# A change to a kernel

A Trainium2 kernel in Tile. Each change is traced through the code before it is run; then its result is given, and at the end why.

## The kernel

This version passes the check below.

~~~python
import math
from contextlib import ExitStack
import concourse.bass as bass
import concourse.tile as tile
from concourse import mybir
from concourse.masks import make_identity
from concourse._compat import with_exitstack
F32 = mybir.dt.float32
AF = mybir.ActivationFunctionType
OP = mybir.AluOpType
P = 128
NEG = -9000000000000000.0
TINY = 1.1754944e-38
GROUP = 4
@with_exitstack
def gnn_stack_kernel(ctx: ExitStack, tc: tile.TileContext, t: dict, out: bass.AP):
    nc = tc.nc
    x_in, adj_in = t["x"], t["adj"]
    B, N, D = x_in.shape
    NB, DB = N // P, D // P
    assert NB == 2 and DB == 2
    H0, H1 = 4, 8
    HD0, HD1 = D // H0, D // H1
    HID = t["L2_gnn_W1"].shape[1]
    HB = HID // P
    const = ctx.enter_context(tc.tile_pool(name="const", bufs=1))
    io = ctx.enter_context(tc.tile_pool(name="io", bufs=GROUP))
    work = ctx.enter_context(tc.tile_pool(name="work", bufs=GROUP))
    big = ctx.enter_context(tc.tile_pool(name="big", bufs=GROUP))
    head = ctx.enter_context(tc.tile_pool(name="head", bufs=3))
    small = ctx.enter_context(tc.tile_pool(name="small", bufs=2 * GROUP))
    psum = ctx.enter_context(tc.tile_pool(name="psum", bufs=6, space=bass.MemoryType.PSUM))
    psum_av = ctx.enter_context(tc.tile_pool(name="psum_av", bufs=2, space=bass.MemoryType.PSUM))
    def load_graph(b):
        x = io.tile([P, NB, D], F32, tag="x", name="x")
        adj = io.tile([P, NB, N], F32, tag="adj", name="adj")
        nc.sync.dma_start(x, x_in[b].rearrange("(n p) d -> p n d", p=P))
        nc.sync.dma_start(adj, adj_in[b].rearrange("(n p) m -> p n m", p=P))
        return x, adj
    loaded = {b: load_graph(b) for b in range(min(GROUP, B))}
    ident = const.tile([P, P], F32, name="ident")
    make_identity(nc, ident)
    ones = const.tile([P, 1], F32, name="ones")
    nc.vector.memset(ones, 1.0)
    pick = const.tile([P, H0, H0], F32, name="pick")
    nc.gpsimd.memset(pick, 0.0)
    for h in range(H0):
        nc.gpsimd.memset(pick[:, h, h:h + 1], 1.0)
    mhalf = const.tile([P, 8], F32, name="mhalf")
    nc.vector.memset(mhalf, -0.5)
    def weight(name):
        rows, cols = t[name].shape
        w = const.tile([P, rows // P, cols], F32, name=name)
        nc.scalar.dma_start(w, t[name].rearrange("(k p) f -> p k f", p=P))
        return w
    def row(ap, name):
        r = const.tile([P, ap.shape[0]], F32, name=name)
        nc.scalar.dma_start(r, bass.AP(tensor=ap.tensor, offset=ap.offset, ap=[[0, P], [1, ap.shape[0]]]))
        return r
    def column(ap, name):
        c = const.tile([P, ap.shape[0] // P], F32, name=name)
        nc.scalar.dma_start(c, ap.rearrange("(k p) -> p k", p=P))
        return c
    w0_q, w0_k, w0_l = weight("L0_gnn_W_q"), weight("L0_gnn_W_k"), weight("L0_gnn_W_lin")
    b0_l = row(t["L0_gnn_b_lin"], "b0_l")
    g0, b0 = row(t["L0_gnn_ln_g"], "g0"), row(t["L0_gnn_ln_b"], "b0")
    w1_q, w1_k, w1_v, w1_o = (weight(f"L1_gnn_W{c}") for c in "qkvo")
    b1_q, b1_k = column(t["L1_gnn_bq"], "b1_q"), column(t["L1_gnn_bk"], "b1_k")
    b1_v, b1_o = row(t["L1_gnn_bv"], "b1_v"), row(t["L1_gnn_bo"], "b1_o")
    w2_1, w2_2 = weight("L2_gnn_W1"), weight("L2_gnn_W2")
    b2_1, r2 = column(t["L2_gnn_b1"], "b2_1"), column(t["L2_gnn_rms_weight"], "r2")
    b2_2 = row(t["L2_gnn_b2"], "b2_2")
    eps2 = row(t["L2_gnn_epsilon"], "eps2")
    g3, b3 = row(t["L3_gnn_gamma"], "g3"), row(t["L3_gnn_beta"], "b3")
    a3 = row(t["L3_gnn_a"].rearrange("a one -> (a one)"), "a3")
    eps_id = const.tile([P, P], F32, name="eps_id")
    nc.vector.tensor_scalar(eps_id, ident, eps2[:, 0:1], None, op0=OP.mult)
    w3 = const.tile([P, DB, D + 1], F32, name="w3")
    nc.scalar.dma_start(w3[:, :, :D], t["L3_gnn_W"].rearrange("(k p) f -> p k f", p=P))
    w3_a2 = const.tile([P, DB, P], F32, name="w3_a2")
    scratch = const.tile([P, D], F32, name="scratch")
    wa = const.tile([P, DB], F32, name="wa")
    for k in range(DB):
        nc.vector.scalar_tensor_tensor(scratch, w3[:, k, :D], 1.0, a3[:, :D], op0=OP.mult, op1=OP.mult,
                                       accum_out=w3[:, k, D:])
        nc.vector.scalar_tensor_tensor(scratch, w3[:, k, :D], 1.0, a3[:, D:], op0=OP.mult, op1=OP.mult,
                                       accum_out=wa[:, k:k + 1])
        nc.vector.tensor_copy(w3_a2[:, k, :], wa[:, k:k + 1].to_broadcast([P, P]))
    def bank():
        return psum.tile([P, 512], F32, tag="ps", name="ps")
    def blocks(ps, n=2):
        return ps.rearrange("p (n c) -> p n c", n=n)
    def transposed(src):
        ps = blocks(bank())
        for j in range(2):
            for i in range(2):
                nc.tensor.transpose(ps[:, j, i * P:(i + 1) * P], src[:, i, j * P:(j + 1) * P], ident)
        return ps
    def copied(ps, name, pool=work):
        dst = pool.tile([P, 2, 2 * P], F32, tag=name, name=name)
        nc.scalar.copy(dst, ps)
        return dst
    def feature_major(w, xT):
        ps = blocks(bank())
        for o in range(2):
            for k in range(DB):
                nc.tensor.matmul(ps[:, o, :], w[:, k, o * P:(o + 1) * P], xT[:, k, :],
                                 start=(k == 0), stop=(k == DB - 1))
        return ps
    def token_major(xT, w):
        kb = xT.shape[1]
        ps = blocks(bank())
        for n in range(NB):
            for k in range(kb):
                nc.tensor.matmul(ps[:, n, :], xT[:, k, n * P:(n + 1) * P], w[:, k, :],
                                 start=(k == 0), stop=(k == kb - 1))
        return ps
    def row_b(r):
        return r[:, None, :].to_broadcast([P, NB, D])
    def stats(src):
        mv = small.tile([P, NB, 2], F32, tag="mv", name="mv")
        for n in range(NB):
            st = small.tile([P, 6], F32, tag="st", name="st")
            nc.vector.bn_stats(st, src[:, n, :])
            nc.vector.bn_aggr(mv[:, n, :], st)
        rs = small.tile([P, NB], F32, tag="rs", name="rs")
        nc.gpsimd.tensor_scalar(rs, mv[:, :, 1], 1e-5, None, op0=OP.add)
        nc.gpsimd.tensor_tensor(rs, rs, mhalf[:, :NB], OP.pow)
        return mv, rs
    def normed(src, pool, name):
        mv, rs = stats(src)
        dst = pool.tile([P, NB, D], F32, tag=name, name=name)
        for n in range(NB):
            nc.vector.tensor_scalar(dst[:, n, :], src[:, n, :], mv[:, n, 0:1], rs[:, n:n + 1],
                                    op0=OP.subtract, op1=OP.mult)
        return dst
    def plus_row(x, r):
        xb = work.tile([P, NB, D], F32, tag="xb", name="xb")
        nc.gpsimd.tensor_tensor(xb, x, row_b(r), OP.add)
        return xb
    def softmax(logits, negmask, scale):
        s = head.tile([P, NB, N], F32, tag="s", name="s")
        low = small.tile([P, NB], F32, tag="low", name="low")
        for n in range(NB):
            nc.vector.tensor_tensor_reduce(out=s[:, n, :], in0=logits[:, n, :], in1=negmask[:, n, :],
                                           scale=-scale, scalar=3.0e38, op0=OP.add, op1=OP.min,
                                           accum_out=low[:, n:n + 1])
        e = head.tile([P, NB, N], F32, tag="e", name="e")
        r = small.tile([P, NB], F32, tag="r", name="r")
        for n in range(NB):
            nc.scalar.activation(e[:, n, :], s[:, n, :], AF.Exp, bias=low[:, n:n + 1], scale=-1.0,
                                 accum_out=r[:, n:n + 1])
        nc.vector.reciprocal(r, r)
        return e, r
    def graph(b):
        x, adj = loaded.pop(b)
        xT = copied(transposed(x), "xT")
        adjT = copied(transposed(adj), "adjT")
        negmask = work.tile([P, NB, N], F32, tag="negmask", name="negmask")
        nc.vector.tensor_scalar(negmask, adj, 0.0, NEG, op0=OP.is_le, op1=OP.mult)
        yield
        qk = []
        for w, name in ((w0_q, "qT"), (w0_k, "kT")):
            ps = feature_major(w, xT)
            low = head.tile([P, 2, N], F32, tag="lrelu", name="lrelu", bufs=2)
            nc.scalar.activation(low, ps, AF.Copy, scale=0.01)
            y = work.tile([P, 2, N], F32, tag=name, name=name)
            nc.vector.tensor_tensor(y, ps, low, OP.max)
            qk.append(y)
        qT, kT = qk
        ps = token_major(xT, w0_l)
        v = work.tile([P, NB, D], F32, tag="v", name="v0")
        nc.vector.tensor_tensor(v, ps, row_b(b0_l), OP.add)
        nc.vector.scalar_tensor_tensor(v, v, 0.01, v, op0=OP.mult, op1=OP.max)
        xb = plus_row(x, b0)
        yield
        att = big.tile([P, H0, NB, N], F32, tag="big", name="att")
        for hp in range(H0 // 2):
            pss = [blocks(bank()) for _ in range(2)]
            for m in range(NB):
                for i in range(2):
                    s = slice(i * HD0, (i + 1) * HD0)
                    nc.tensor.matmul(pss[i][:, m, :], kT[s, hp, m * P:(m + 1) * P], qT[s, hp, :],
                                     start=True, stop=True)
            for i in range(2):
                h = 2 * hp + i
                nc.scalar.activation(att[:, h], pss[i], AF.Sigmoid, scale=HD0 ** -0.5)
                nc.vector.tensor_tensor(att[:, h], att[:, h], adjT, OP.mult)
        yield
        ps = bank()[:H0, :N]
        for h in range(H0):
            for m in range(NB):
                nc.tensor.matmul(ps, pick[:, h, :], att[:, h, m, :], start=(h + m == 0),
                                 stop=(h + m == H0 + NB - 2))
        deg = small.tile([H0, N], F32, tag="deg", name="deg", bufs=2)
        nc.scalar.copy(deg, ps)
        yield
        ps = bank()[:, :NB * H0].rearrange("p (n h) -> p n h", n=NB)
        for n in range(NB):
            nc.tensor.transpose(ps[:, n, :], deg[:, n * P:(n + 1) * P], ident[:H0, :H0])
        dp = small.tile([P, NB, H0], F32, tag="dp", name="dp")
        nc.vector.tensor_scalar(dp, ps, TINY, None, op0=OP.max)
        nc.gpsimd.tensor_tensor(dp, dp, mhalf[:, :NB * H0].rearrange("p (n h) -> p n h", n=NB), OP.pow)
        dis = small.tile([P, NB, H0], F32, tag="dis", name="dis")
        nc.vector.scalar_tensor_tensor(dis, ps, 0.0, dp, op0=OP.is_gt, op1=OP.mult)
        dis_b = dis.rearrange("p n h -> p (n h)")[:, :, None].to_broadcast([P, NB * H0, HD0])
        nc.vector.tensor_tensor(v.rearrange("p n (h d) -> p (n h) d", h=H0),
                                v.rearrange("p n (h d) -> p (n h) d", h=H0), dis_b, OP.mult)
        yield
        ps = blocks(bank())
        for h in range(H0):
            r0 = h % 2 * HD0
            for m in range(NB):
                nc.tensor.matmul(ps[r0:r0 + HD0, h // 2, :], v[:, m, h * HD0:(h + 1) * HD0], att[:, h, m, :],
                                 start=(m == 0), stop=(m == NB - 1))
        ps = transposed(copied(ps, "xT"))
        y = work.tile([P, NB, D], F32, tag="y", name="y")
        nc.vector.tensor_tensor(y.rearrange("p n (h d) -> p (n h) d", h=H0),
                                ps.rearrange("p n (h d) -> p (n h) d", h=H0), dis_b, OP.mult)
        mv, rs = stats(y)
        for n in range(NB):
            nc.vector.scalar_tensor_tensor(y[:, n, :], y[:, n, :], mv[:, n, 0:1], g0,
                                           op0=OP.subtract, op1=OP.mult)
            nc.vector.scalar_tensor_tensor(y[:, n, :], y[:, n, :], rs[:, n:n + 1], xb[:, n, :],
                                           op0=OP.mult, op1=OP.add)
        x = normed(y, work, "x1")
        yield
        xT = copied(transposed(x), "xT")
        xb = plus_row(x, b1_o)
        yield
        qk = []
        for w, c, name in ((w1_q, b1_q, "qT"), (w1_k, b1_k, "kT")):
            ps = feature_major(w, xT)
            y = work.tile([P, 2, N], F32, tag=name, name=name)
            nc.vector.tensor_tensor(y, ps, c[:, :, None].to_broadcast([P, 2, N]), OP.add)
            qk.append(y)
        qT, kT = qk
        ps = token_major(xT, w1_v)
        v = work.tile([P, NB, D], F32, tag="v", name="v1")
        nc.vector.tensor_tensor(v, ps, row_b(b1_v), OP.add)
        yield
        av = blocks(psum_av.tile([P, 512], F32, tag="av", name="av"))
        for hq in range(H1 // 4):
            pss = [blocks(bank()) for _ in range(4)]
            for n in range(NB):
                for i in range(4):
                    s = slice(i * HD1, (i + 1) * HD1)
                    nc.tensor.matmul(pss[i][:, n, :], qT[s, hq, n * P:(n + 1) * P], kT[s, hq, :],
                                     start=True, stop=True)
            for i in range(4):
                h = 4 * hq + i
                e, r = softmax(pss[i], negmask, HD1 ** -0.5)
                for n in range(NB):
                    nc.vector.tensor_scalar(e[:, n, :], e[:, n, :], r[:, n:n + 1], None, op0=OP.mult)
                eT = copied(transposed(e), "eT", head)
                for m in range(NB):
                    nc.tensor.matmul(av[i * HD1:(i + 1) * HD1, hq, :], v[:, m, h * HD1:(h + 1) * HD1],
                                     eT[:, m, :], start=(m == 0), stop=(m == NB - 1))
        yT = copied(av, "xT")
        yield
        ps = token_major(yT, w1_o)
        y = work.tile([P, NB, D], F32, tag="y", name="y")
        nc.vector.tensor_tensor(y, ps, xb, OP.add)
        x = normed(y, work, "x1")
        for n in range(NB):
            d = adjT[:, n, n * P:(n + 1) * P]
            nc.gpsimd.tensor_tensor(d, d, eps_id, OP.add)
        yield
        ps = blocks(bank())
        for k in range(DB):
            for m in range(NB):
                nc.tensor.matmul(ps[:, k, :], x[:, m, k * P:(k + 1) * P], adjT[:, m, :],
                                 start=(m == 0), stop=(m == NB - 1))
        aggT = copied(ps, "xT")
        xb = plus_row(x, b2_2)
        yield
        hT = big.tile([P, HB, N], F32, tag="big", name="hT")
        sums = [bank() for _ in range(NB)]
        for j in range(0, HB, 2):
            ps = blocks(bank())
            for i in range(2):
                for k in range(DB):
                    nc.tensor.matmul(ps[:, i, :], w2_1[:, k, (j + i) * P:(j + i + 1) * P], aggT[:, k, :],
                                     start=(k == 0), stop=(k == DB - 1))
            nc.vector.tensor_tensor(hT[:, j:j + 2, :], ps,
                                    b2_1[:, j:j + 2, None].to_broadcast([P, 2, N]), OP.add)
            sq = head.tile([P, 2, N], F32, tag="sq", name="sq")
            nc.scalar.activation(sq, hT[:, j:j + 2, :], AF.Square)
            for i in range(2):
                for n in range(NB):
                    nc.tensor.matmul(sums[n][:, 0:1], sq[:, i, n * P:(n + 1) * P], ones,
                                     start=(j + i == 0), stop=(j + i == HB - 1))
        rs = small.tile([P, NB], F32, tag="rs", name="rs")
        for n in range(NB):
            nc.vector.tensor_scalar(rs[:, n:n + 1], sums[n][:, 0:1], 1.0 / HID, 1e-6,
                                    op0=OP.mult, op1=OP.add)
        nc.gpsimd.tensor_tensor(rs, rs, mhalf[:, :NB], OP.pow)
        yield
        ps = bank()
        for n in range(NB):
            nc.tensor.transpose(ps[:, n * P:(n + 1) * P], rs[:, n:n + 1].to_broadcast([P, P]), ident)
        for j in range(HB):
            nc.vector.scalar_tensor_tensor(hT[:, j, :], hT[:, j, :], r2[:, j:j + 1], ps[:, :N],
                                           op0=OP.mult, op1=OP.mult)
            if j % 4 == 3:
                nc.scalar.activation(hT[:, j - 3:j + 1, :], hT[:, j - 3:j + 1, :], AF.Silu)
        yield
        ps = token_major(hT, w2_2)
        y = work.tile([P, NB, D], F32, tag="y", name="y")
        nc.vector.tensor_tensor(y, ps, xb, OP.add)
        x = normed(y, work, "x1")
        yield
        xT = copied(transposed(x), "xT")
        v = work.tile([P, NB, D], F32, tag="v", name="v3")
        s1 = small.tile([P, NB], F32, tag="s1", name="s1")
        for n in range(NB):
            ps = bank()[:, :D + 1]
            for k in range(DB):
                nc.tensor.matmul(ps, xT[:, k, n * P:(n + 1) * P], w3[:, k, :],
                                 start=(k == 0), stop=(k == DB - 1))
            nc.scalar.copy(v[:, n, :], ps[:, :D])
            nc.scalar.copy(s1[:, n:n + 1], ps[:, D:])
        yield
        ps = bank()[:, :N]
        for k in range(DB):
            nc.tensor.matmul(ps, w3_a2[:, k, :], xT[:, k, :], start=(k == 0), stop=(k == DB - 1))
        e = work.tile([P, NB, N], F32, tag="qT", name="e3")
        for n in range(NB):
            nc.vector.tensor_scalar(e[:, n, :], ps, s1[:, n:n + 1], None, op0=OP.add)
        nc.vector.scalar_tensor_tensor(e, e, 0.2, e, op0=OP.mult, op1=OP.max)
        e, r = softmax(e, negmask, 1.0)
        eT = copied(transposed(e), "eT", head)
        yield
        ps = token_major(eT, v)
        y = work.tile([P, NB, D], F32, tag="y", name="y")
        for n in range(NB):
            nc.vector.tensor_scalar(y[:, n, :], ps[:, n, :], r[:, n:n + 1], None, op0=OP.mult)
        mv, rs = stats(y)
        for n in range(NB):
            nc.vector.scalar_tensor_tensor(y[:, n, :], y[:, n, :], mv[:, n, 0:1], g3,
                                           op0=OP.subtract, op1=OP.mult)
            nc.vector.scalar_tensor_tensor(y[:, n, :], y[:, n, :], rs[:, n:n + 1], b3,
                                           op0=OP.mult, op1=OP.add)
        yield
        nc.scalar.activation(y, y, AF.Gelu)
        nc.vector.tensor_tensor(y, y, x, OP.add)
        o = normed(y, head, "o")
        nc.sync.dma_start(out[b].rearrange("(n p) d -> p n d", p=P), o)
    for b0_ in range(0, B, GROUP):
        running = [graph(b) for b in range(b0_, min(b0_ + GROUP, B))]
        step = 0
        while running:
            for g in list(running):
                if next(g, running) is running:
                    running.remove(g)
            if step == 3:
                for b in range(b0_ + GROUP, min(b0_ + 2 * GROUP, B)):
                    loaded[b] = load_graph(b)
            step += 1
_INS = [
    "x", "adj",
    "L0_gnn_W_lin", "L0_gnn_b_lin", "L0_gnn_W_q", "L0_gnn_W_k", "L0_gnn_ln_g", "L0_gnn_ln_b",
    "L1_gnn_Wq", "L1_gnn_bq", "L1_gnn_Wk", "L1_gnn_bk", "L1_gnn_Wv", "L1_gnn_bv", "L1_gnn_Wo", "L1_gnn_bo",
    "L2_gnn_epsilon", "L2_gnn_W1", "L2_gnn_b1", "L2_gnn_rms_weight", "L2_gnn_W2", "L2_gnn_b2",
    "L3_gnn_W", "L3_gnn_a", "L3_gnn_gamma", "L3_gnn_beta",
]
def kernel(**inputs):
    import numpy as np
    import concourse.bacc as bacc
    from concourse.bass_utils import run_bass_kernel_spmd
    nc = bacc.Bacc("TRN2", target_bir_lowering=False, num_devices=1)
    arrays, t = {}, {}
    for name in _INS:
        a = np.ascontiguousarray(inputs[name])
        if a.ndim == 0:
            a = a.reshape(1)
        arrays[f"in_{name}"] = a
        t[name] = nc.dram_tensor(f"in_{name}", a.shape, mybir.dt.from_np(a.dtype), kind="ExternalInput").ap()
    out = nc.dram_tensor("out_0", arrays["in_x"].shape, F32, kind="ExternalOutput").ap()
    with tile.TileContext(nc) as tc:
        gnn_stack_kernel(tc, t, out)
    return run_bass_kernel_spmd(nc, [arrays], core_ids=[0]).results[0]["out_0"]
~~~

## The check

Each version is built for the chip and then run in the instruction-level simulator with its race detector on. The run must end, and the outputs must be finite and agree with the reference within bounds. A version can fail by a data race, a semaphore race, a deadlock, NaN or inf, wrong values, a read of memory that it has not written, or a refusal by the build. The simulator fills memory that was never written with NaN and refuses most reads of bytes that still belong to an earlier tile. Tile gives a tile its slot at its first write; tiles of one tag take their slots in the order in which the code first writes them, while other ready work may be reordered; a deadlock over slots is found when the kernel is built. The race detector takes semaphore waits and drains, with what follows from them, as order. Queue order serves between TensorE's matmuls and transposes, except in the row-tile case below; on another engine it does not order a compute instruction's write after an earlier compute instruction's read, whatever the distance. It also counts as data races, when nothing orders them, two engines on one PSUM bank and 32-partition quadrant, reads included; two matmuls from different row tiles of one tiling mode into one bank and quadrant; and two Pool instructions in which different Q7 cores both read or both write the same 16 partitions, the cores being counted from each operand's start partition. A wait on an engine's compute instruction covers its earlier compute instructions. Most reads of SBUF or PSUM bytes last written under another tensor's name are refused, padding included.

## Change 1, to the kernel above

~~~diff
--- before.py
+++ after.py
@@ -11,11 +11,11 @@
 P = 128
 NEG = -9000000000000000.0
 TINY = 1.1754944e-38
-GROUP = 4
+PAIR = 2
 @with_exitstack
 def gnn_stack_kernel(ctx: ExitStack, tc: tile.TileContext, t: dict, out: bass.AP):
     nc = tc.nc
-    x_in, adj_in = t["x"], t["adj"]
+    x_in, xT_in, adj_in, adjT_in = t["x"], t["xT"], t["adj"], t["adjT"]
     B, N, D = x_in.shape
     NB, DB = N // P, D // P
     assert NB == 2 and DB == 2
@@ -24,28 +24,33 @@
     HID = t["L2_gnn_W1"].shape[1]
     HB = HID // P
     const = ctx.enter_context(tc.tile_pool(name="const", bufs=1))
-    io = ctx.enter_context(tc.tile_pool(name="io", bufs=GROUP))
-    work = ctx.enter_context(tc.tile_pool(name="work", bufs=GROUP))
-    big = ctx.enter_context(tc.tile_pool(name="big", bufs=GROUP))
-    head = ctx.enter_context(tc.tile_pool(name="head", bufs=3))
-    small = ctx.enter_context(tc.tile_pool(name="small", bufs=2 * GROUP))
-    psum = ctx.enter_context(tc.tile_pool(name="psum", bufs=6, space=bass.MemoryType.PSUM))
-    psum_av = ctx.enter_context(tc.tile_pool(name="psum_av", bufs=2, space=bass.MemoryType.PSUM))
+    io = ctx.enter_context(tc.tile_pool(name="io", bufs=3))
+    long = ctx.enter_context(tc.tile_pool(name="long", bufs=7))
+    work = ctx.enter_context(tc.tile_pool(name="work", bufs=3))
+    big = ctx.enter_context(tc.tile_pool(name="big", bufs=3))
+    head = ctx.enter_context(tc.tile_pool(name="head", bufs=4))
+    small = ctx.enter_context(tc.tile_pool(name="small", bufs=8))
+    psum = ctx.enter_context(tc.tile_pool(name="psum", bufs=7, space=bass.MemoryType.PSUM))
+    psum_av = ctx.enter_context(tc.tile_pool(name="psum_av", bufs=1, space=bass.MemoryType.PSUM))
+    loaded = {}
     def load_graph(b):
+        if b >= B or b in loaded:
+            return
         x = io.tile([P, NB, D], F32, tag="x", name="x")
-        adj = io.tile([P, NB, N], F32, tag="adj", name="adj")
-        nc.sync.dma_start(x, x_in[b].rearrange("(n p) d -> p n d", p=P))
-        nc.sync.dma_start(adj, adj_in[b].rearrange("(n p) m -> p n m", p=P))
-        return x, adj
-    loaded = {b: load_graph(b) for b in range(min(GROUP, B))}
+        xT = io.tile([P, DB, N], F32, tag="x0T", name="x0T")
+        adj = long.tile([P, NB, N], F32, tag="adj", name="adj")
+        adjT = long.tile([P, NB, N], F32, tag="adjT", name="adjT")
+        for dst, src in ((xT, xT_in), (adjT, adjT_in), (x, x_in), (adj, adj_in)):
+            nc.sync.dma_start(dst, src[b].rearrange("(n p) d -> p n d", p=P))
+        loaded[b] = x, xT, adj, adjT
+    for b in range(PAIR):
+        load_graph(b)
     ident = const.tile([P, P], F32, name="ident")
     make_identity(nc, ident)
-    ones = const.tile([P, 1], F32, name="ones")
+    ones = const.tile([P, 32], F32, name="ones")
     nc.vector.memset(ones, 1.0)
-    pick = const.tile([P, H0, H0], F32, name="pick")
-    nc.gpsimd.memset(pick, 0.0)
-    for h in range(H0):
-        nc.gpsimd.memset(pick[:, h, h:h + 1], 1.0)
+    mean_of = const.tile([P, 1], F32, name="mean_of")
+    nc.vector.memset(mean_of, 1.0 / (32 * HID))
     mhalf = const.tile([P, 8], F32, name="mhalf")
     nc.vector.memset(mhalf, -0.5)
     def weight(name):
@@ -65,8 +70,8 @@
     b0_l = row(t["L0_gnn_b_lin"], "b0_l")
     g0, b0 = row(t["L0_gnn_ln_g"], "g0"), row(t["L0_gnn_ln_b"], "b0")
     w1_q, w1_k, w1_v, w1_o = (weight(f"L1_gnn_W{c}") for c in "qkvo")
-    b1_q, b1_k = column(t["L1_gnn_bq"], "b1_q"), column(t["L1_gnn_bk"], "b1_k")
-    b1_v, b1_o = row(t["L1_gnn_bv"], "b1_v"), row(t["L1_gnn_bo"], "b1_o")
+    b1_q, b1_v = column(t["L1_gnn_bq"], "b1_q"), column(t["L1_gnn_bv"], "b1_v")
+    b1_o = row(t["L1_gnn_bo"], "b1_o")
     w2_1, w2_2 = weight("L2_gnn_W1"), weight("L2_gnn_W2")
     b2_1, r2 = column(t["L2_gnn_b1"], "b2_1"), column(t["L2_gnn_rms_weight"], "r2")
     b2_2 = row(t["L2_gnn_b2"], "b2_2")
@@ -75,29 +80,30 @@
     a3 = row(t["L3_gnn_a"].rearrange("a one -> (a one)"), "a3")
     eps_id = const.tile([P, P], F32, name="eps_id")
     nc.vector.tensor_scalar(eps_id, ident, eps2[:, 0:1], None, op0=OP.mult)
-    w3 = const.tile([P, DB, D + 1], F32, name="w3")
+    w3 = const.tile([P, DB, D + 2], F32, name="w3")
     nc.scalar.dma_start(w3[:, :, :D], t["L3_gnn_W"].rearrange("(k p) f -> p k f", p=P))
-    w3_a2 = const.tile([P, DB, P], F32, name="w3_a2")
     scratch = const.tile([P, D], F32, name="scratch")
-    wa = const.tile([P, DB], F32, name="wa")
     for k in range(DB):
-        nc.vector.scalar_tensor_tensor(scratch, w3[:, k, :D], 1.0, a3[:, :D], op0=OP.mult, op1=OP.mult,
-                                       accum_out=w3[:, k, D:])
-        nc.vector.scalar_tensor_tensor(scratch, w3[:, k, :D], 1.0, a3[:, D:], op0=OP.mult, op1=OP.mult,
-                                       accum_out=wa[:, k:k + 1])
-        nc.vector.tensor_copy(w3_a2[:, k, :], wa[:, k:k + 1].to_broadcast([P, P]))
+        for i in range(2):
+            nc.vector.scalar_tensor_tensor(scratch, w3[:, k, :D], 1.0, a3[:, i * D:(i + 1) * D], op0=OP.mult,
+                                           op1=OP.mult, accum_out=w3[:, k, D + i:D + i + 1])
     def bank():
         return psum.tile([P, 512], F32, tag="ps", name="ps")
     def blocks(ps, n=2):
         return ps.rearrange("p (n c) -> p n c", n=n)
+    ps = bank()[:, :D]
+    for k in range(DB):
+        nc.tensor.matmul(ps, b1_v[:, k:k + 1].to_broadcast([P, P]), w1_o[:, k, :], start=(k == 0), stop=(k == DB - 1))
+    c1 = const.tile([P, D], F32, name="c1")
+    nc.vector.tensor_tensor(c1, ps, b1_o, OP.add)
     def transposed(src):
         ps = blocks(bank())
         for j in range(2):
             for i in range(2):
                 nc.tensor.transpose(ps[:, j, i * P:(i + 1) * P], src[:, i, j * P:(j + 1) * P], ident)
         return ps
-    def copied(ps, name, pool=work):
-        dst = pool.tile([P, 2, 2 * P], F32, tag=name, name=name)
+    def copied(ps, name, pool=work, tag=None, bufs=None):
+        dst = pool.tile([P, 2, 2 * P], F32, tag=tag or name, name=name, bufs=bufs)
         nc.scalar.copy(dst, ps)
         return dst
     def feature_major(w, xT):
@@ -107,14 +113,11 @@
                 nc.tensor.matmul(ps[:, o, :], w[:, k, o * P:(o + 1) * P], xT[:, k, :],
                                  start=(k == 0), stop=(k == DB - 1))
         return ps
-    def token_major(xT, w):
+    def token_major(xT, w, n, ps, k0=0, k1=None):
         kb = xT.shape[1]
-        ps = blocks(bank())
-        for n in range(NB):
-            for k in range(kb):
-                nc.tensor.matmul(ps[:, n, :], xT[:, k, n * P:(n + 1) * P], w[:, k, :],
-                                 start=(k == 0), stop=(k == kb - 1))
-        return ps
+        for k in range(k0, kb if k1 is None else k1):
+            nc.tensor.matmul(ps[:, n, :], xT[:, k, n * P:(n + 1) * P], w[:, k, :],
+                             start=(k == 0), stop=(k == kb - 1))
     def row_b(r):
         return r[:, None, :].to_broadcast([P, NB, D])
     def stats(src):
@@ -127,52 +130,48 @@
         nc.gpsimd.tensor_scalar(rs, mv[:, :, 1], 1e-5, None, op0=OP.add)
         nc.gpsimd.tensor_tensor(rs, rs, mhalf[:, :NB], OP.pow)
         return mv, rs
-    def normed(src, pool, name):
-        mv, rs = stats(src)
-        dst = pool.tile([P, NB, D], F32, tag=name, name=name)
+    def normed(src, mv, rs, pool, name, bufs=None):
+        dst = pool.tile([P, NB, D], F32, tag=name, name=name, bufs=bufs)
         for n in range(NB):
             nc.vector.tensor_scalar(dst[:, n, :], src[:, n, :], mv[:, n, 0:1], rs[:, n:n + 1],
                                     op0=OP.subtract, op1=OP.mult)
         return dst
     def plus_row(x, r):
-        xb = work.tile([P, NB, D], F32, tag="xb", name="xb")
+        xb = work.tile([P, NB, D], F32, tag="xb", name="xb", bufs=4)
         nc.gpsimd.tensor_tensor(xb, x, row_b(r), OP.add)
         return xb
-    def softmax(logits, negmask, scale):
-        s = head.tile([P, NB, N], F32, tag="s", name="s")
+    def softmax(logits, negmask, scale, r, e=None):
+        if e is None:
+            e = head.tile([P, NB, N], F32, tag="e", name="e", bufs=6)
         low = small.tile([P, NB], F32, tag="low", name="low")
         for n in range(NB):
-            nc.vector.tensor_tensor_reduce(out=s[:, n, :], in0=logits[:, n, :], in1=negmask[:, n, :],
+            nc.vector.tensor_tensor_reduce(out=e[:, n, :], in0=logits[:, n, :], in1=negmask[:, n, :],
                                            scale=-scale, scalar=3.0e38, op0=OP.add, op1=OP.min,
                                            accum_out=low[:, n:n + 1])
-        e = head.tile([P, NB, N], F32, tag="e", name="e")
-        r = small.tile([P, NB], F32, tag="r", name="r")
-        for n in range(NB):
-            nc.scalar.activation(e[:, n, :], s[:, n, :], AF.Exp, bias=low[:, n:n + 1], scale=-1.0,
+            nc.scalar.activation(e[:, n, :], e[:, n, :], AF.Exp, bias=low[:, n:n + 1], scale=-1.0,
                                  accum_out=r[:, n:n + 1])
-        nc.vector.reciprocal(r, r)
-        return e, r
-    def graph(b):
-        x, adj = loaded.pop(b)
-        xT = copied(transposed(x), "xT")
-        adjT = copied(transposed(adj), "adjT")
-        negmask = work.tile([P, NB, N], F32, tag="negmask", name="negmask")
-        nc.vector.tensor_scalar(negmask, adj, 0.0, NEG, op0=OP.is_le, op1=OP.mult)
-        yield
+        return e
+    def layer_0(g):
+        x, xT, adj, adjT = loaded.pop(g["b"])
+        g["adjT"] = adjT
         qk = []
-        for w, name in ((w0_q, "qT"), (w0_k, "kT")):
+        for w, name in ((w0_q, "qT0"), (w0_k, "kT0")):
             ps = feature_major(w, xT)
-            low = head.tile([P, 2, N], F32, tag="lrelu", name="lrelu", bufs=2)
-            nc.scalar.activation(low, ps, AF.Copy, scale=0.01)
-            y = work.tile([P, 2, N], F32, tag=name, name=name)
-            nc.vector.tensor_tensor(y, ps, low, OP.max)
+            y = work.tile([P, 2, N], F32, tag=name, name=name, bufs=2)
+            nc.scalar.activation(y, ps, AF.Copy, scale=0.01)
+            nc.vector.tensor_tensor(y, ps, y, OP.max)
             qk.append(y)
+            yield
         qT, kT = qk
-        ps = token_major(xT, w0_l)
+        ps = blocks(bank())
+        for n in range(NB):
+            token_major(xT, w0_l, n, ps)
         v = work.tile([P, NB, D], F32, tag="v", name="v0")
         nc.vector.tensor_tensor(v, ps, row_b(b0_l), OP.add)
         nc.vector.scalar_tensor_tensor(v, v, 0.01, v, op0=OP.mult, op1=OP.max)
         xb = plus_row(x, b0)
+        nc.vector.tensor_scalar(adj, adj, 0.0, NEG, op0=OP.is_le, op1=OP.mult)
+        g["negmask"] = adj
         yield
         att = big.tile([P, H0, NB, N], F32, tag="big", name="att")
         for hp in range(H0 // 2):
@@ -186,18 +185,18 @@
                 h = 2 * hp + i
                 nc.scalar.activation(att[:, h], pss[i], AF.Sigmoid, scale=HD0 ** -0.5)
                 nc.vector.tensor_tensor(att[:, h], att[:, h], adjT, OP.mult)
-        yield
-        ps = bank()[:H0, :N]
-        for h in range(H0):
-            for m in range(NB):
-                nc.tensor.matmul(ps, pick[:, h, :], att[:, h, m, :], start=(h + m == 0),
-                                 stop=(h + m == H0 + NB - 2))
-        deg = small.tile([H0, N], F32, tag="deg", name="deg", bufs=2)
+            yield
+        ps = bank()[:, :N]
+        for m in range(NB):
+            for h in range(H0):
+                nc.tensor.matmul(ps[h * 32:(h + 1) * 32], ones, att[:, h, m, :], start=(m == 0), stop=(m == NB - 1))
+        deg = small.tile([P, N], F32, tag="deg", name="deg", bufs=2)
         nc.scalar.copy(deg, ps)
         yield
-        ps = bank()[:, :NB * H0].rearrange("p (n h) -> p n h", n=NB)
-        for n in range(NB):
-            nc.tensor.transpose(ps[:, n, :], deg[:, n * P:(n + 1) * P], ident[:H0, :H0])
+        ps = bank()[:, :N].rearrange("p (n h c) -> p n h c", n=NB, h=H0)
+        for n in range(NB):
+            nc.tensor.transpose(ps[:, n], deg[:, n * P:(n + 1) * P], ident)
+        ps = ps[:, :, :, 0]
         dp = small.tile([P, NB, H0], F32, tag="dp", name="dp")
         nc.vector.tensor_scalar(dp, ps, TINY, None, op0=OP.max)
         nc.gpsimd.tensor_tensor(dp, dp, mhalf[:, :NB * H0].rearrange("p (n h) -> p n h", n=NB), OP.pow)
@@ -208,38 +207,47 @@
                                 v.rearrange("p n (h d) -> p (n h) d", h=H0), dis_b, OP.mult)
         yield
         ps = blocks(bank())
-        for h in range(H0):
-            r0 = h % 2 * HD0
+        for hp in range(H0 // 2):
             for m in range(NB):
-                nc.tensor.matmul(ps[r0:r0 + HD0, h // 2, :], v[:, m, h * HD0:(h + 1) * HD0], att[:, h, m, :],
-                                 start=(m == 0), stop=(m == NB - 1))
-        ps = transposed(copied(ps, "xT"))
+                for i in range(2):
+                    h = 2 * hp + i
+                    nc.tensor.matmul(ps[i * HD0:(i + 1) * HD0, hp, :], v[:, m, h * HD0:(h + 1) * HD0],
+                                     att[:, h, m, :], start=(m == 0), stop=(m == NB - 1))
+        yT = copied(ps, "yT", tag="fT", bufs=4)
+        yield
+        ps = transposed(yT)
         y = work.tile([P, NB, D], F32, tag="y", name="y")
         nc.vector.tensor_tensor(y.rearrange("p n (h d) -> p (n h) d", h=H0),
                                 ps.rearrange("p n (h d) -> p (n h) d", h=H0), dis_b, OP.mult)
         mv, rs = stats(y)
+        yield
         for n in range(NB):
             nc.vector.scalar_tensor_tensor(y[:, n, :], y[:, n, :], mv[:, n, 0:1], g0,
                                            op0=OP.subtract, op1=OP.mult)
             nc.vector.scalar_tensor_tensor(y[:, n, :], y[:, n, :], rs[:, n:n + 1], xb[:, n, :],
                                            op0=OP.mult, op1=OP.add)
-        x = normed(y, work, "x1")
-        yield
-        xT = copied(transposed(x), "xT")
-        xb = plus_row(x, b1_o)
-        yield
-        qk = []
-        for w, c, name in ((w1_q, b1_q, "qT"), (w1_k, b1_k, "kT")):
-            ps = feature_major(w, xT)
-            y = work.tile([P, 2, N], F32, tag=name, name=name)
-            nc.vector.tensor_tensor(y, ps, c[:, :, None].to_broadcast([P, 2, N]), OP.add)
-            qk.append(y)
-        qT, kT = qk
-        ps = token_major(xT, w1_v)
-        v = work.tile([P, NB, D], F32, tag="v", name="v1")
-        nc.vector.tensor_tensor(v, ps, row_b(b1_v), OP.add)
+        mv, rs = stats(y)
+        yield
+        x = normed(y, mv, rs, work, "x1", 4)
+        g["xb"] = plus_row(x, c1)
+        yield
+        g["xT"] = copied(transposed(x), "xT")
+    def layer_1(g):
+        xT, negmask = g["xT"], g["negmask"]
+        ps = feature_major(w1_q, xT)
+        qT = work.tile([P, 2, N], F32, tag="qT1", name="qT1", bufs=2)
+        nc.vector.tensor_tensor(qT, ps, b1_q[:, :, None].to_broadcast([P, 2, N]), OP.add)
+        yield
+        kT = work.tile([P, 2, N], F32, tag="kT1", name="kT1", bufs=2)
+        nc.scalar.copy(kT, feature_major(w1_k, xT))
+        yield
+        ps = blocks(bank())
+        for n in range(NB):
+            token_major(xT, w1_v, n, ps)
+        v = copied(ps, "v")
         yield
         av = blocks(psum_av.tile([P, 512], F32, tag="av", name="av"))
+        r = small.tile([P, NB, H1], F32, tag="r", name="r", bufs=4)
         for hq in range(H1 // 4):
             pss = [blocks(bank()) for _ in range(4)]
             for n in range(NB):
@@ -247,35 +255,53 @@
                     s = slice(i * HD1, (i + 1) * HD1)
                     nc.tensor.matmul(pss[i][:, n, :], qT[s, hq, n * P:(n + 1) * P], kT[s, hq, :],
                                      start=True, stop=True)
+            es = []
             for i in range(4):
-                h = 4 * hq + i
-                e, r = softmax(pss[i], negmask, HD1 ** -0.5)
-                for n in range(NB):
-                    nc.vector.tensor_scalar(e[:, n, :], e[:, n, :], r[:, n:n + 1], None, op0=OP.mult)
-                eT = copied(transposed(e), "eT", head)
-                for m in range(NB):
+                es.append(softmax(pss[i], negmask, HD1 ** -0.5, r[:, :, 4 * hq + i]))
+                if i % 2:
+                    yield
+            eTs = []
+            for e in es:
+                eTs.append(copied(transposed(e), "eT", head))
+                if len(eTs) % 2 == 0:
+                    yield
+            for m in range(NB):
+                for i in range(4):
+                    h = 4 * hq + i
                     nc.tensor.matmul(av[i * HD1:(i + 1) * HD1, hq, :], v[:, m, h * HD1:(h + 1) * HD1],
-                                     eT[:, m, :], start=(m == 0), stop=(m == NB - 1))
-        yT = copied(av, "xT")
-        yield
-        ps = token_major(yT, w1_o)
+                                     eTs[i][:, m, :], start=(m == 0), stop=(m == NB - 1))
+            yield
+        nc.vector.reciprocal(r, r)
+        rr = work.tile([P, NB, H1, HD1], F32, tag="fT", name="rr", bufs=4)
+        nc.vector.tensor_copy(rr, r[:, :, :, None].to_broadcast([P, NB, H1, HD1]))
+        rb = copied(transposed(rr.rearrange("p n h c -> p n (h c)")), "rb", tag="fT", bufs=4)
+        yT = work.tile([P, 2, N], F32, tag="fT", name="yT", bufs=4)
+        nc.vector.tensor_tensor(yT, av, rb, OP.mult)
+        yield
+        ps = blocks(bank())
+        for n in range(NB):
+            token_major(yT, w1_o, n, ps)
         y = work.tile([P, NB, D], F32, tag="y", name="y")
-        nc.vector.tensor_tensor(y, ps, xb, OP.add)
-        x = normed(y, work, "x1")
-        for n in range(NB):
-            d = adjT[:, n, n * P:(n + 1) * P]
+        nc.vector.tensor_tensor(y, ps, g["xb"], OP.add)
+        mv, rs = stats(y)
+        for n in range(NB):
+            d = g["adjT"][:, n, n * P:(n + 1) * P]
             nc.gpsimd.tensor_tensor(d, d, eps_id, OP.add)
         yield
+        g["x"] = normed(y, mv, rs, work, "x1", 4)
+        g["xb"] = plus_row(g["x"], b2_2)
+    def layer_2(g):
+        x, adjT = g["x"], g["adjT"]
         ps = blocks(bank())
         for k in range(DB):
             for m in range(NB):
                 nc.tensor.matmul(ps[:, k, :], x[:, m, k * P:(k + 1) * P], adjT[:, m, :],
                                  start=(m == 0), stop=(m == NB - 1))
-        aggT = copied(ps, "xT")
-        xb = plus_row(x, b2_2)
+        aggT = copied(ps, "aggT", tag="fT", bufs=4)
         yield
         hT = big.tile([P, HB, N], F32, tag="big", name="hT")
-        sums = [bank() for _ in range(NB)]
+        sums = bank()[:, :N]
+        sqs = []
         for j in range(0, HB, 2):
             ps = blocks(bank())
             for i in range(2):
@@ -284,16 +310,23 @@
                                      start=(k == 0), stop=(k == DB - 1))
             nc.vector.tensor_tensor(hT[:, j:j + 2, :], ps,
                                     b2_1[:, j:j + 2, None].to_broadcast([P, 2, N]), OP.add)
-            sq = head.tile([P, 2, N], F32, tag="sq", name="sq")
+            sq = head.tile([P, 2, N], F32, tag="sq", name="sq", bufs=3)
             nc.scalar.activation(sq, hT[:, j:j + 2, :], AF.Square)
-            for i in range(2):
-                for n in range(NB):
-                    nc.tensor.matmul(sums[n][:, 0:1], sq[:, i, n * P:(n + 1) * P], ones,
-                                     start=(j + i == 0), stop=(j + i == HB - 1))
+            sqs.append(sq)
+            yield
+            if len(sqs) == 2:
+                for i in range(4):
+                    nc.tensor.matmul(sums[i * 32:(i + 1) * 32], ones, sqs[i // 2][:, i % 2, :],
+                                     start=(j == 2), stop=(j == HB - 2))
+                sqs = []
+        part = small.tile([P, N], F32, tag="part", name="part", bufs=2)
+        nc.scalar.copy(part, sums)
+        yield
+        ps = bank()
+        for n in range(NB):
+            nc.tensor.matmul(ps[:, n:n + 1], part[:, n * P:(n + 1) * P], mean_of, start=True, stop=True)
         rs = small.tile([P, NB], F32, tag="rs", name="rs")
-        for n in range(NB):
-            nc.vector.tensor_scalar(rs[:, n:n + 1], sums[n][:, 0:1], 1.0 / HID, 1e-6,
-                                    op0=OP.mult, op1=OP.add)
+        nc.vector.tensor_scalar(rs, ps[:, :NB], 1e-6, None, op0=OP.add)
         nc.gpsimd.tensor_tensor(rs, rs, mhalf[:, :NB], OP.pow)
         yield
         ps = bank()
@@ -304,59 +337,77 @@
                                            op0=OP.mult, op1=OP.mult)
             if j % 4 == 3:
                 nc.scalar.activation(hT[:, j - 3:j + 1, :], hT[:, j - 3:j + 1, :], AF.Silu)
-        yield
-        ps = token_major(hT, w2_2)
+                yield
+        ps = blocks(bank())
+        for n in range(NB):
+            token_major(hT, w2_2, n, ps)
+            yield
         y = work.tile([P, NB, D], F32, tag="y", name="y")
-        nc.vector.tensor_tensor(y, ps, xb, OP.add)
-        x = normed(y, work, "x1")
-        yield
-        xT = copied(transposed(x), "xT")
-        v = work.tile([P, NB, D], F32, tag="v", name="v3")
-        s1 = small.tile([P, NB], F32, tag="s1", name="s1")
-        for n in range(NB):
-            ps = bank()[:, :D + 1]
+        nc.vector.tensor_tensor(y, ps, g["xb"], OP.add)
+        mv, rs = stats(y)
+        yield
+        g["x"] = normed(y, mv, rs, work, "x1", 4)
+    def layer_3(g):
+        x, negmask = g["x"], g["negmask"]
+        xT = copied(transposed(x), "xT3", tag="xT")
+        yield
+        v = work.tile([P, NB, D + 2], F32, tag="v3", name="v3", bufs=2)
+        for n in range(NB):
+            ps = bank()[:, :D + 2]
             for k in range(DB):
                 nc.tensor.matmul(ps, xT[:, k, n * P:(n + 1) * P], w3[:, k, :],
                                  start=(k == 0), stop=(k == DB - 1))
-            nc.scalar.copy(v[:, n, :], ps[:, :D])
-            nc.scalar.copy(s1[:, n:n + 1], ps[:, D:])
+            nc.scalar.copy(v[:, n, :], ps)
+        low = small.tile([P, NB], F32, tag="s1", name="s1")
+        nc.vector.tensor_scalar(low, v[:, :, D], 0.2, None, op0=OP.mult)
         yield
         ps = bank()[:, :N]
-        for k in range(DB):
-            nc.tensor.matmul(ps, w3_a2[:, k, :], xT[:, k, :], start=(k == 0), stop=(k == DB - 1))
-        e = work.tile([P, NB, N], F32, tag="qT", name="e3")
-        for n in range(NB):
-            nc.vector.tensor_scalar(e[:, n, :], ps, s1[:, n:n + 1], None, op0=OP.add)
-        nc.vector.scalar_tensor_tensor(e, e, 0.2, e, op0=OP.mult, op1=OP.max)
-        e, r = softmax(e, negmask, 1.0)
+        for n in range(NB):
+            nc.tensor.transpose(ps[:, n * P:(n + 1) * P], v[:, n, D + 1:D + 2].to_broadcast([P, P]), ident)
+        e = head.tile([P, NB, N], F32, tag="e", name="e3", bufs=6)
+        for n in range(NB):
+            nc.scalar.activation(e[:, n, :], ps, AF.Identity, bias=low[:, n:n + 1], scale=0.2)
+            nc.vector.scalar_tensor_tensor(e[:, n, :], ps, v[:, n, D:D + 1], e[:, n, :], op0=OP.add, op1=OP.max)
+        r = small.tile([P, NB], F32, tag="r3", name="r3")
+        softmax(e, negmask, 1.0, r, e)
+        nc.vector.reciprocal(r, r)
+        yield
         eT = copied(transposed(e), "eT", head)
         yield
-        ps = token_major(eT, v)
+        ps = blocks(bank())
+        for n in range(NB):
+            token_major(eT, v[:, :, :D], n, ps)
         y = work.tile([P, NB, D], F32, tag="y", name="y")
         for n in range(NB):
             nc.vector.tensor_scalar(y[:, n, :], ps[:, n, :], r[:, n:n + 1], None, op0=OP.mult)
         mv, rs = stats(y)
+        yield
         for n in range(NB):
             nc.vector.scalar_tensor_tensor(y[:, n, :], y[:, n, :], mv[:, n, 0:1], g3,
                                            op0=OP.subtract, op1=OP.mult)
             nc.vector.scalar_tensor_tensor(y[:, n, :], y[:, n, :], rs[:, n:n + 1], b3,
                                            op0=OP.mult, op1=OP.add)
-        yield
         nc.scalar.activation(y, y, AF.Gelu)
         nc.vector.tensor_tensor(y, y, x, OP.add)
-        o = normed(y, head, "o")
-        nc.sync.dma_start(out[b].rearrange("(n p) d -> p n d", p=P), o)
-    for b0_ in range(0, B, GROUP):
-        running = [graph(b) for b in range(b0_, min(b0_ + GROUP, B))]
-        step = 0
-        while running:
-            for g in list(running):
-                if next(g, running) is running:
-                    running.remove(g)
-            if step == 3:
-                for b in range(b0_ + GROUP, min(b0_ + 2 * GROUP, B)):
-                    loaded[b] = load_graph(b)
-            step += 1
+        mv, rs = stats(y)
+        yield
+        o = normed(y, mv, rs, head, "o", 2)
+        nc.sync.dma_start(out[g["b"]].rearrange("(n p) d -> p n d", p=P), o)
+    layers = (layer_0, layer_1, layer_2, layer_3)
+    pieces = (12, 17, 13, 8)
+    pairs = [[{"b": b} for b in range(b0_, min(b0_ + PAIR, B))] for b0_ in range(0, B, PAIR)]
+    for rnd in range(len(pairs) + len(layers) - 1):
+        if rnd + 1 < len(pairs):
+            for g in pairs[rnd + 1]:
+                load_graph(g["b"])
+        order = []
+        for s, layer in enumerate(layers):
+            if 0 <= rnd - s < len(pairs):
+                for i, g in enumerate(pairs[rnd - s]):
+                    run = layer(g)
+                    order += [((k + 0.5 * i) / pieces[s], -s, i, run) for k in range(pieces[s] + 8)]
+        for *_, run in sorted(order, key=lambda o: o[:3]):
+            next(run, None)
 _INS = [
     "x", "adj",
     "L0_gnn_W_lin", "L0_gnn_b_lin", "L0_gnn_W_q", "L0_gnn_W_k", "L0_gnn_ln_g", "L0_gnn_ln_b",
@@ -370,8 +421,11 @@
     from concourse.bass_utils import run_bass_kernel_spmd
     nc = bacc.Bacc("TRN2", target_bir_lowering=False, num_devices=1)
     arrays, t = {}, {}
-    for name in _INS:
-        a = np.ascontiguousarray(inputs[name])
+    given = {name: np.asarray(inputs[name]) for name in _INS}
+    for name in ("x", "adj"):
+        given[name + "T"] = given[name].swapaxes(-1, -2)
+    for name, a in given.items():
+        a = np.ascontiguousarray(a)
         if a.ndim == 0:
             a = a.reshape(1)
         arrays[f"in_{name}"] = a
~~~

### Trace

1. The hunks in order.
- Head: `GROUP = 4` becomes `PAIR = 2`; host-made `xT` and `adjT` are new inputs.
- Pools: `io` 3, new `long` 7, `work` 3, `big` 3, `head` 4, `small` 8, `psum` 7, `psum_av` 1.
- Loading: four DMAs per graph; `adj` and `adjT` live in `long`.
- Constants: `ones` [P,32], `mean_of`, `c1`; `pick`, `w3_a2`, `b1_k` and the row `b1_v` go; `w3` gets D+2 columns.
- Helpers: `copied` takes tag and bufs, `token_major` takes one n and a bank, `softmax` works in place.
- `graph` is split into `layer_0` to `layer_3`, with new column-tiled degree and RMS sums and with normalisation after AV.
- The driver interleaves the layers of different pairs by a sorted key. The host adds two transposed arrays.

2. Inputs. `given[name + "T"] = given[name].swapaxes(-1, -2)` is followed by `np.ascontiguousarray(a)` and `t[name] = ...` over `given`, so `t["xT"]` and `t["adjT"]` exist. This closes.

3. Space. Layer 2 has 1 + HB/2 + 2 + HB/4 + 2 + 2 pieces; `pieces` gives 13, so HB = 8 and HID = 1024. Bytes per partition, rounded to 32:
- const: small tiles 704, w0 6144, w1 8192, w2 16384, seven rows 7168, columns and eps 160, a3 2048, eps_id 512, w3 2080, scratch and c1 2048; total 45440.
- io 12288; long 28672; big 24576.
- work: qT0, kT0, qT1, kT1 at 4096 each, v, y, xT at 6144 each, xb, fT, x1 at 8192 each, v3 4160; total 63552.
- head: e 12288, eT 8192, sq 6144, o 4096; total 30720.
- small: eight tags at 256, r 256, deg and part 2048 each; total 6400.

The sum is 211648. The Trainium skill's SBUF page gives 224 KiB less 16 KiB, that is 212992. It fits by about 1,200 bytes. PSUM is 7 + 1 = 8 banks, which also fits.

4. Arithmetic. Dropping `b1_k` adds a constant per query row, which softmax cancels. `c1` is `b1_v` through `w1_o` plus `b1_o`, valid because the weights sum to one. `rb` is `r` spread over 32 features per head and transposed, so `rb[feature, hq, token]` matches `av[i * HD1.., hq, :]`. In layer 2, each quadrant of `sums` holds 32 equal rows, and `mean_of` = 1/(32·HID) undoes that. For layer 3, 0.2·s2 + 0.2·s1 against s2 + s1 under max is the leaky ReLU. No fault.

5. PSUM flags. Is a partial sum lost when groups interleave? `ps[h * 32:(h + 1) * 32]` and `sums[i * 32:(i + 1) * 32]` put each open group in its own quadrant. The Trainium skill's PSUM page states that a first matmul clears bits per bank and written quadrant, not data, so finished `hp = 0` columns survive the start of `hp = 1`. Column tiles sharing a bank in different quadrants are allowed. This closes.

6. `nc.tensor.transpose(ps[:, n], deg[...], ident)` has an output of [P,4,32] for 128 columns. It is a contiguous run of 128 fp32; whether the builder objects to the shape is not printed.

7. `long` slots. In round rnd, `load_graph` asks for graphs 2rnd+2 and 2rnd+3, while `adj` stays in use until layer 3. The second load waits on the `adj` of graph 2rnd-4, whose last read is the `softmax` of the next round. Does that read depend on the late load? Layer 0 uses `adj` only in `nc.vector.tensor_scalar(adj, adj, 0.0, NEG, ...)`; its banks and `att` do not need it. The blocked operation can be passed by ready work, so no cycle arises here.

8. `psum_av`, one slot, with two graphs in layer 1. Call them A (i = 0) and B (i = 1). Keys are `(k + 0.5 * i) / 17`. Layer 1 by piece: k=0 qT, 1 kT, 2 v, 3 and 4 the softmaxes of hq = 0, 5 and 6 the `eT` copies, 7 the av matmuls, 8 and 9 softmax, 10 and 11 `eT`, 12 av matmuls, 13 `nc.vector.tensor_tensor(yT, av, rb, OP.mult)`. A first writes `av` at 7/17 and B at 7.5/17. Tile order gives the slot to A first. A's last access is piece 13, so B's first av matmul has to wait for A's piece 13. Does A need anything that B holds meanwhile?

9. `eT` has the four slots of `head`, since `eTs.append(copied(transposed(e), "eT", head))` passes no bufs. Writes come in code order:
- A piece 5 (5/17): A0, A1.
- B piece 5 (5.5/17): B0, B1.
- A piece 6 (6/17): A2, A3.
- B piece 6 (6.5/17): B2, B3.
- A piece 10 (10/17): A4, A5; and so on.

After A0, A1, B0, B1 all four slots are full. A2 needs a release. B0 and B1 are read only by B's av matmuls, which wait for A's `av`. A0 is last read by A's matmul with m = 1, i = 0, which the code places after m = 0, i = 2, a reader of A2. If the same-bank order holds those matmuls in place, the cycle is already closed.

10. Suppose the most favourable reordering: A's matmuls for i = 0 and 1 in both m go early. A0 and A1 are freed, A2 and A3 enter, A finishes hq = 0 and frees both. Next in tag order are B2 and B3, which take those slots. Now B0 to B3 hold all four. A4 cannot be written. A4 to A7 feed A's hq = 1 matmuls, those feed A's piece 13, that releases `av`, that lets B's first av matmul run, and only that frees B0 to B3. The cycle is closed under any reordering, because A4 comes after B3 in its tag and B's `av` comes after A's.

11. Does it occur? Round 1 runs layer 1 on `pairs[0]`, two graphs whenever B is at least 2. B is not printed, but a kernel with a group of 4, pairs and a seven-deep `long` is shaped for more. Layer 3's `eT` has not started in round 1 and could only add demand.

12. The remaining places: `e` has six slots against four per graph, but A's four are consumed only as `eT` advances, so it adds pressure to the same cycle. Layer 3's `ps` is read by ScalarE and VectorE, and Tile serialises such a pair on one bank. The in-place `e` uses equal patterns on both sides. These come later than the build.

13. Weighing: the space sum closes tightly, the numbers and flags are sound, and the transpose shape is only possible trouble. The cycle between one `av` slot and four `eT` slots with two interleaved graphs is certain on every schedule and is met while slots are assigned. The forecast is a deadlock found at build.

Verdict before the run: it deadlocks (chance of passing: 5 in 100).

### Result

The version deadlocked.

~~~text
DeadlockException: Deadlock detected!
Tile adjT_1104 (needed by I-1106, InstDMACopy from kernel.py::44) is waiting for a slot of tag 'adjT' (without tag= or offset=, a tile's tag is its name) of pool 'long' (bufs=7); all of that tag's slots are held by adjT_1096, adjT_170, adjT_178, adjT_430, adjT_438, adjT_85, adjT_93.
Tile adj_1103 (needed by I-1108, InstDMACopy from kernel.py::44) is waiting for a slot of tag 'adj' (without tag= or offset=, a tile's tag is its name) of pool 'long' (bufs=7); all of that tag's slots are held by adj_1095, adj_169, adj_177, adj_429, adj_437, adj_84, adj_92.
Tile x_1101 (needed by I-1107, InstDMACopy from kernel.py::44) is waiting for a slot of tag 'x' (without tag= or offset=, a tile's tag is its name) of pool 'io' (bufs=3); all of that tag's slots are held by x_1093, x_427, x_435.
Tile v0_585 (needed by I-586, InstTensorTensor from kernel.py::170) is waiting for a slot of tag 'v' of pool 'work' (bufs=3); all of that tag's slots are held by v0_522, v_500, v_515.
Tile x0T_1102 (needed by I-1105, InstDMACopy from kernel.py::44) is waiting for a slot of tag 'x0T' (without tag= or offset=, a tile's tag is its name) of pool 'io' (bufs=3); all of that tag's slots are held by x0T_1094, x0T_428, x0T_436.
Tile av_554 (needed by I-732, InstMatmult from kernel.py::271) is waiting for a slot of tag 'av' (without tag= or offset=, a tile's tag is its name) of pool 'psum_av' (bufs=1); all of that tag's slots are held by av_528.
Tile eT_680 (needed by I-681, InstTensorCopy from kernel.py::107) is waiting for a slot of tag 'eT' (without tag= or offset=, a tile's tag is its name) of pool 'head' (bufs=4); all of that tag's slots are held by eT_642, eT_649, eT_656, eT_663.
Tile ps_775 (needed by I-779, InstMatmult from kernel.py::256) is waiting for a slot of tag 'ps' (without tag= or offset=, a tile's tag is its name) of pool 'psum' (bufs=7); all of that tag's slots are held by ps_580, ps_675, ps_682, ps_699, ps_706, ps_753, ps_754.
[cut]
~~~

## Trying a fix

Steps 8 and 9: `eT_680` is A2, its slots hold A0, A1, B0, B1; `av_554`, B's, waits on `av_528`. A repair needs two `av` banks and pairwise use of `eT`. Same slip: two `hT` and two `att` in three `big` slots; `xb`, `v` alike, hence spacing and in-place `x`.

~~~diff
--- before.py
+++ after.py
@@ -31,6 +31,6 @@
     head = ctx.enter_context(tc.tile_pool(name="head", bufs=4))
     small = ctx.enter_context(tc.tile_pool(name="small", bufs=8))
-    psum = ctx.enter_context(tc.tile_pool(name="psum", bufs=7, space=bass.MemoryType.PSUM))
-    psum_av = ctx.enter_context(tc.tile_pool(name="psum_av", bufs=1, space=bass.MemoryType.PSUM))
+    psum = ctx.enter_context(tc.tile_pool(name="psum", bufs=6, space=bass.MemoryType.PSUM))
+    psum_av = ctx.enter_context(tc.tile_pool(name="psum_av", bufs=2, space=bass.MemoryType.PSUM))
     loaded = {}
     def load_graph(b):
@@ -170,5 +170,6 @@
         nc.vector.tensor_tensor(v, ps, row_b(b0_l), OP.add)
         nc.vector.scalar_tensor_tensor(v, v, 0.01, v, op0=OP.mult, op1=OP.max)
-        xb = plus_row(x, b0)
+        nc.gpsimd.tensor_tensor(x, x, row_b(b0), OP.add)
+        xb = x
         nc.vector.tensor_scalar(adj, adj, 0.0, NEG, op0=OP.is_le, op1=OP.mult)
         g["negmask"] = adj
@@ -265,10 +266,10 @@
                 eTs.append(copied(transposed(e), "eT", head))
                 if len(eTs) % 2 == 0:
+                    for m in range(NB):
+                        for i in range(len(eTs) - 2, len(eTs)):
+                            h = 4 * hq + i
+                            nc.tensor.matmul(av[i * HD1:(i + 1) * HD1, hq, :], v[:, m, h * HD1:(h + 1) * HD1],
+                                             eTs[i][:, m, :], start=(m == 0), stop=(m == NB - 1))
                     yield
-            for m in range(NB):
-                for i in range(4):
-                    h = 4 * hq + i
-                    nc.tensor.matmul(av[i * HD1:(i + 1) * HD1, hq, :], v[:, m, h * HD1:(h + 1) * HD1],
-                                     eTs[i][:, m, :], start=(m == 0), stop=(m == NB - 1))
             yield
         nc.vector.reciprocal(r, r)
@@ -395,5 +396,5 @@
         nc.sync.dma_start(out[g["b"]].rearrange("(n p) d -> p n d", p=P), o)
     layers = (layer_0, layer_1, layer_2, layer_3)
-    pieces = (12, 17, 13, 8)
+    pieces = (17, 17, 13, 8)
     pairs = [[{"b": b} for b in range(b0_, min(b0_ + PAIR, B))] for b0_ in range(0, B, PAIR)]
     for rnd in range(len(pairs) + len(layers) - 1):
@@ -406,5 +407,5 @@
                 for i, g in enumerate(pairs[rnd - s]):
                     run = layer(g)
-                    order += [((k + 0.5 * i) / pieces[s], -s, i, run) for k in range(pieces[s] + 8)]
+                    order += [((k + (0.5 if s else 5) * i) / pieces[s], -s, i, run) for k in range(pieces[s] + 8)]
         for *_, run in sorted(order, key=lambda o: o[:3]):
             next(run, None)
~~~

Each `eT` pair is read in its own piece, and both graphs own an `av` bank. Layer 0's second graph starts five pieces later, so `att` and `v0` take slots its partner freed; adding `b0` in `x` spares two `xb` slots. PSUM stays at eight banks and SBUF does not grow. The risk is six `ps` banks while six `e` slots stall up to five of them, and a race or value fault still hidden by the build failure. Chance of passing: 68 in 100.

The patched version passed the check.

The patched version passed; it was not run on a chip. It cures the fault for the check. It gives up one `ps` bank, half of each four-way `av` interleave, and much of layer 0's overlap between its two graphs. No run tested the hunks for `big`, `v` and `xb` alone, so their need rests on the code. The try says that a repair "needs" two `av` banks and pairwise use of `eT`, which is too strong: by the code, holding back layer 1's second graph until the first has finished with `av` would also break this cycle. Eight `eT` slots, with the two `av` banks, would need 8192 bytes more; step 3 leaves about 1,200.

## Why change 1 failed

The rule is the message's own: a tile waits while every slot of its tag is held. In the code as changed, one graph's `eT` tiles could be freed only after the other graph had finished with `av`, and that graph needed the same `eT` slots. In the state that the message prints, the first graph's own A0 and A1 were held as well: the code places their matmuls with m = 1 after the m = 0 matmuls that read A2 and A3, which were still to be written. The pairwise reading in the patch removes that part.

Before the change, each head's `eT` was read in the piece that wrote it, with no yield between a graph's first and last use of `av`, and there were two `av` slots.

On a chip. The build stops while the instructions are being ordered, so no program exists and nothing reaches a chip.

The trace in hindsight. A clause of step 12 is false and did not matter to the verdict: it has A's `e` tiles consumed only as `eT` advances, but their last readers are the transposes into a bank, which come before the `eT` copy. Steps 8 and 9 decided it. Step 10's early release was not what happened, though its argument still closes.

Step 3 took HB = 8 from `pieces`, a guess: layer 1's 15 yields make 16 pieces, not 17. The byte sum recounts to 211648 on that assumption. Step 11 rested on the unprinted B; the held `adj` tiles show seven graphs with a slot and an eighth requested.

Step 6's open shape is settled for the builder, since the patched version leaves that transpose as it is. Step 7's slot wait appears in the message, likely as a consequence.

The trace did not count `big`, `v` or `xb` over the interleaved layers; the code asks each for more slots at once than it has.

To carry over. When generators are interleaved over shared pools, list each tag's first writes in code order, and check that no generator holds so many slots of a tag that another cannot finish, while the release of those slots waits for a slot that the other holds.
